# A change to a kernel

A Trainium2 kernel in raw Bass. Each change is traced through the code before it is run; then its result is given, and at the end why.

## The inputs

From the reference program:

~~~python
kernel_name = 'mk_lm_tower_d2_tok_ids768_r4_0a9972'
~~~

The reference program's inputs, by name, type and shape:

~~~text
x: int32 [32, 128]
L0_tok_emb_table: float32 [50257, 192]
L0_tok_ln_gamma: float32 [192]
L0_tok_ln_beta: float32 [192]
L0_attn_w_qkv: float32 [192, 576]
L0_attn_b_qkv: float32 [576]
L0_attn_w_proj: float32 [192, 192]
L0_attn_b_proj: float32 [192]
L0_ffn_Wqk: float32 [192, 384]
L0_ffn_bqk: float32 [384]
L0_ffn_Wv: float32 [3, 192, 64]
L0_ffn_bv: float32 [3, 64]
L0_ffn_conv_w: float32 [64, 1, 3]
L0_ffn_conv_b: float32 [64]
L0_ffn_glob: float32 [4, 64]
L0_ffn_pos_bias: float32 [64, 64]
L0_ffn_Wg1: float32 [192, 32]
L0_ffn_bg1: float32 [32]
L0_ffn_Wg2: float32 [32, 3]
L0_ffn_bg2: float32 [3]
L0_ffn_Wp: float32 [192, 192]
L0_ffn_bp: float32 [192]
L1_attn_ln_w: float32 [192]
L1_attn_w_comp: float32 [192, 128]
L1_attn_w_qkv: float32 [128, 576]
L1_attn_w_reso: float32 [128, 48]
L1_attn_qn_w: float32 [16]
L1_attn_kn_w: float32 [16]
L1_attn_w_outgate: float32 [128, 192]
L1_attn_head_decay: float32 [12]
L1_attn_temperature: float32 [1]
L1_attn_w_proj: float32 [192, 192]
L1_attn_memn_w: float32 [192]
L1_attn_ffn_ln_w: float32 [192]
L1_attn_w1: float32 [192, 512]
L1_attn_w2: float32 [192, 512]
L1_attn_w3: float32 [512, 192]
L1_ffn_ln1_g: float32 [192]
L1_ffn_ln1_b: float32 [192]
L1_ffn_in_proj_w: float32 [576, 192]
L1_ffn_in_proj_b: float32 [576]
L1_ffn_out_proj_w: float32 [192, 192]
L1_ffn_out_proj_b: float32 [192]
L1_ffn_ln2_g: float32 [192]
L1_ffn_ln2_b: float32 [192]
L1_ffn_router_w: float32 [8, 192]
L1_ffn_router_b: float32 [8]
L1_ffn_w1: float32 [8, 192, 768]
L1_ffn_b1: float32 [8, 768]
L1_ffn_w2: float32 [8, 768, 192]
L1_ffn_b2: float32 [8, 192]
~~~

## The kernel

This version passes the check below. Parts that the changes do not touch are left out, as marked.

~~~python
from contextlib import ExitStack
import concourse.bass as bass
import numpy as np
from concourse import mybir
F32 = mybir.dt.float32
BF16 = mybir.dt.bfloat16
I32 = mybir.dt.int32
U32 = mybir.dt.uint32
ALU = mybir.AluOpType
ACT = mybir.ActivationFunctionType
X = mybir.AxisListType.X
RMAX = bass.bass_isa.ReduceOp.max
RADD = bass.bass_isa.ReduceOp.add
P = 128
T = 32
D = 192
C = 96
H = 12
DH = 16
G = 4
NG = T // G
# ... lines 22 to 24 left out
E, FF = 8, 768
# ... lines 26 to 30 left out
def per(g, n, k):
    return g * n + k
class Chain:
    def __init__(self, eng, sem):
        self.eng, self.sem, self.k = eng, sem, 0
    def step(self, ins):
        self.k += 1
        ins.then_inc(self.sem, 1)
        self.eng.wait_ge(self.sem, self.k)
    def clear(self):
        self.eng.sem_clear(self.sem)
        self.k = 0
def table(name):
    pos = np.arange(P, dtype=np.float32)
    if name == "identity":
        return np.eye(P, dtype=np.float32)
# ... lines 47 to 59 left out
    if name == "causal_t":
        return (pos[:, None] <= pos[None, :]).astype(np.float32)
    if name == "count":
        return np.concatenate([np.tile(pos + 1, (P, 1)), (pos + 1)[:, None]], 1).astype(np.float32)
    if name == "select":
        s = np.zeros((P, 3, P), np.float32)
# ... lines 66 to 69 left out
    if name == "rank":
        return np.tile(8.0 - np.arange(E, dtype=np.float32), (P, G)).astype(np.float32)
    raise KeyError(name)
TABLES = {"identity": P, "positions": D, "rotary": 4 * DH // 2, "causal": P, "causal_t": P, "count": P + 1,
          "select": 3 * P, "rank": G * E}
def tower(nc, a, out):
    with ExitStack() as ctx:
        def sb(name, shape, dt=F32):
            return ctx.enter_context(nc.sbuf_tensor(name, shape, dt))
        def sem(name):
            return ctx.enter_context(nc.semaphore(name))
        bank = [ctx.enter_context(nc.psum_tensor(f"bank{i}", [P, 512], F32)) for i in range(8)]
        resid = sb("resid", [P, T * D])
        R1 = sb("R1", [P, 12288])
        R2 = sb("R2", [P, 9216])
        R3 = sb("R3", [P, T * D])
        qk_all = R1[:, :].bitcast(BF16).rearrange("p (o n) -> p o n", o=6)
        xqT_all = R2[:, 0:4096].bitcast(BF16).rearrange("p (c n) -> p c n", c=2)
        vq_all = R2[:, 4096:4096 + T * D // 2].bitcast(BF16)
        ident = sb("ident", [P, P])
        identb = sb("identb", [P, P], BF16)
        pos = sb("pos", [P, D])
        selb = sb("selb", [P, 3, P], BF16)
        ones_m128 = sb("ones_m128", [P, P], BF16)
        mhalf = sb("mhalf", [P, 96])
        gam = sb("gam", [P, D])
        bet = sb("bet", [P, D])
# ... lines 97 to 101 left out
        def work(n, dt=F32, fresh=False):
            if fresh:
                used[0] = 0
            words = n if dt in (F32, I32, U32) else (n + 1) // 2
            at = used[0]
            used[0] += words
            assert used[0] <= 9984, used[0]
            w = WK[:, at:at + words]
            return w if dt == F32 else w.bitcast(dt)
        wq32 = work(2 * 768, fresh=True).rearrange("p (c n) -> p c n", c=2)
        wv32 = work(2 * D).rearrange("p (c n) -> p c n", c=2)
        wp32 = work(2 * D).rearrange("p (c n) -> p c n", c=2)
        wtmp = work(2 * 768).rearrange("p (c n) -> p c n", c=2)
        wq = sb("wq", [P, 2, 768], BF16)
        wv = sb("wv", [P, 2, D], BF16)
# ... lines 117 to 126 stand in the diff
        idt = sb("idt", [32, P], I32)
        ids = sb("ids", [P, T], I32)
        s_load = sem("s_load")
# ... lines 130 to 140 stand in the diff
        def load(eng, dst, src, s=None):
            eng.dma_start(dst, src).then_inc(s_load if s is None else s, 16)
            if s is None:
                first_loads.append(1)
        AP = a
        def rows(name):
            return AP[name].partition_broadcast(P)
        def halves(name):
            return AP[name].rearrange("(c p) n -> p c n", c=2)
        def tiles(x):
            return x.rearrange("p (t d) -> p t d", d=D)
# ... lines 152 to 170 stand in the diff
        xqT = work(2 * N, BF16).rearrange("p (c n) -> p c n", c=2)
        tq = work(6 * N).rearrange("p (o n) -> p o n", o=6)
        tv = work(G * D)
        tv2 = work(G * D)
        qks = work(6 * N, BF16).rearrange("p (o n) -> p o n", o=6)
        vqs = work(G * D, BF16)
        qkn = work(6 * N, BF16).rearrange("p (o n) -> p o n", o=6)
        ex = tq[:, 0:2, :]
        pq = tq[:, 2:5, :].rearrange("p a n -> p (a n)").bitcast(BF16).rearrange("p (b n) -> p b n", b=8)
        flat = fx[:, :, :].rearrange("p t d -> p (t d)")
        pt = [flat[:, 0:256].bitcast(BF16), flat[:, 256:512].bitcast(BF16)]
        ptT = [flat[:, 512:768].bitcast(BF16), tv2[:, 384:640].bitcast(BF16)]
# ... lines 183 to 185 left out
        amx = sb("amx", [P, 4])
        gmx = sb("gmx", [P, 4])
# ... lines 188 to 191 left out
        neg_all = sb("neg_all", [P, T * H])
        sum_all = sb("sum_all", [P, T * H])
        rsum_all = sb("rsum_all", [P, T * H])
        aug_all = sb("aug_all", [P, T * H])
        a_xq, a_xTp, a_xT, a_qkp, a_qk, a_vp, a_v = [sem(n) for n in ("a_xq", "a_xTp", "a_xT", "a_qkp", "a_qk", "a_vp", "a_v")]
        b_sc, b_xT, b_qkp, b_qk, b_vp, b_vq, b_store = [sem(n) for n in (
            "b_sc", "b_xT", "b_qkp", "b_qk", "b_vp", "b_vq", "b_store")]
        b_sp, b_bias, b_exp, b_sum = [sem(n) for n in ("b_sp", "b_bias", "b_exp", "b_sum")]
        b_cur, b_vst = sem("b_cur"), sem("b_vst")
        c_c, c_ln, c_qk, c_pt, c_ptTp, c_ptT, c_sp, c_e, c_p, c_op, c_o = [sem(n) for n in (
            "c_c", "c_ln", "c_qk", "c_pt", "c_ptTp", "c_ptT", "c_sp", "c_e", "c_p", "c_op", "c_o")]
        e_oq, e_oTp, e_oT, e_pp, e_h = [sem(n) for n in ("e_oq", "e_oTp", "e_oT", "e_pp", "e_h")]
        s_att = sem("s_att")
        def group(x, g, w):
# ... lines 206 to 233 stand in the diff
                ch.step(nc.vector.tensor_scalar(fx, tiles(R3[:, bass.ds(n * (G * D), G * D)]), col(RX), MAGIC, ALU.mult,
                                                ALU.add))
                nc.vector.tensor_scalar(xq, fx, MAGIC, None, ALU.subtract).then_inc(a_xq, 1)
            def turn_a(g, last=False):
                for o in range(6):
                    v.wait_ge(a_qk, per(g, 6, o + 1))
                    nc.vector.tensor_reduce(amax[:, bass.ds(g + (8 + 8 * o), 1)], tq[:, o, :], X, ALU.max, **absmax)
                    if o == 1 and not last:
                        quantise(g + 1)
                for b in range(2):
                    v.wait_ge(a_vp, per(g, 2, b + 1))
                    ins = nc.vector.scalar_tensor_tensor(
                        out=tiles(tv[:, 2 * b * D:2 * (b + 1) * D]), in0=pair_of_tiles((7, 0)[b]), scalar=col(XW),
                        in1=bvb[:, :].unsqueeze(1).to_broadcast([P, 2, D]), op0=ALU.mult, op1=ALU.add)
                ins.then_inc(a_v, 1)
                v.wait_ge(a_v, per(g, 1, 1))
                ch.step(nc.vector.tensor_reduce(amax[:, bass.ds(g + 56, 1)], tv, X, ALU.max, **absmax))
                ch.clear()
            quantise(0)
            ch.clear()
            with v.Fori(0, NG - 1) as g:
                turn_a(g)
            turn_a(NG - 1, True)
            ch.step(nc.vector.tensor_reduce(amx[:, 0:3:2], amax[:, 8:56].rearrange("p (a n) -> p a n", a=2), X, ALU.max))
            ch.step(nc.vector.tensor_copy(amx[:, 1:2], amx[:, 2:3]))
            nc.vector.tensor_reduce(amx[:, 2:3], amax[:, 56:64], X, ALU.max).then_inc(s_amx, 1)
            v.wait_ge(s_gmx, 2)
            scales(v, ch, SQ, 3)
            ch.step(nc.vector.tensor_tensor(col(XWQ), col(XW), col(RQ), ALU.mult))
            ch.step(nc.vector.tensor_tensor(col(XWK), col(XW), col(RK), ALU.mult))
            ch.step(nc.vector.scalar_tensor_tensor(out=col(SS), in0=col(SQ), scalar=DH ** -0.5, in1=col(SK),
                                                   op0=ALU.mult, op1=ALU.mult))
            ch.step(nc.vector.reciprocal(col(RSS), col(SS)))
            ch.step(nc.vector.tensor_scalar(bqs[:, 0:3], bqk[:, 0:3], col(RQ), None, ALU.mult))
            ch.step(nc.vector.tensor_scalar(bqs[:, 3:6], bqk[:, 3:6], col(RK), None, ALU.mult))
            nc.vector.memset(sums[:, :], 0.0).then_inc(b_sc, 1)
            v.wait_ge(b_sc, 1)
            ch.clear()
            def part(k, n):
                if k < 2:
                    v.wait_ge(b_vp, per(n, 2, k + 1))
                    ch.step(nc.vector.scalar_tensor_tensor(
                        out=tiles(tv[:, 2 * k * D:2 * (k + 1) * D]), in0=pair_of_tiles(4 + k), scalar=col(XW),
                        in1=bvb[:, :].unsqueeze(1).to_broadcast([P, 2, D]), op0=ALU.mult, op1=ALU.add))
                    if k == 1:
                        ch.step(nc.vector.tensor_scalar(tv2, tv, col(RV), MAGIC, ALU.mult, ALU.add))
                        nc.vector.tensor_scalar(vqs, tv2, MAGIC, None, ALU.subtract).then_inc(b_vq, 1)
                    return
                v.wait_ge(b_qkp, per(n, 6, k - 1))
                ch.step(nc.vector.tensor_scalar(tq[:, k - 2, :], bank[4 + k % 4][:, :], col((XWQ, XWK)[(k - 2) // 3]),
                                                bqs[:, k - 2:k - 1], ALU.mult, ALU.add))
                nc.vector.tensor_scalar(qkn[:, k - 2, :], tq[:, k - 2, :], MAGIC, MAGIC, ALU.add,
                                        ALU.subtract).then_inc(b_qk, 1)
            def turn_b(g, n):
# ... lines 288 to 295 left out
                for u in range(16):
                    if g is not None:
# ... lines 298 to 300 left out
                        nc.vector.tensor_scalar(nbias[:, u, :], neg[:, u, :], col(SS), None, ALU.mult).then_inc(b_bias, 1)
# ... lines 302 to 317 left out
            nc.vector.tensor_reduce(amx[:, 0:1], rsum_all[:, :], X, ALU.max).then_inc(s_amx, 1)
            v.wait_ge(s_gmx, 3)
# ... lines 320 to 323 left out
            nc.vector.tensor_scalar(rsum_all[:, :], rsum_all[:, :], amx[:, 1:2], None, ALU.mult).then_inc(c_c, 1)
# ... lines 325 to 332 left out
            def prepare(n, h):
# ... lines 334 to 341 left out
                nc.vector.tensor_copy(vqb[h], vq_all[:, bass.ds(n * (G * D), G * D)]).then_inc(c_qk, 1)
            def out_of(n, i):
# ... lines 344 to 346 left out
                nc.vector.tensor_scalar(R3[:, bass.ds(n * (G * D) + i * D, D)], ps, col(AV), None, ALU.mult).then_inc(c_o, 1)
            def turn_c(n, h, last=False):
# ... lines 349 to 361 left out
                ch.step(nc.vector.memset(amx[:, 0:1], 0.0))
            prepare(0, 0)
            for n in range(2):
                nc.vector.memset(amx[:, n:n + 1], 0.0).then_inc(c_o, 1)
            v.wait_ge(c_o, 2)
            ch.clear()
            with v.Fori(0, NG // 2 - 1) as g:
                for h in range(2):
                    turn_c(g * 2 + h, h)
                ch.clear()
            turn_c(NG - 2, 0)
            turn_c(NG - 1, 1, True)
            ch.step(nc.vector.tensor_reduce(amx[:, 0:1], amax[:, 0:T], X, ALU.max))
            nc.vector.tensor_scalar(amx[:, 0:1], amx[:, 0:1], col(AV), None, ALU.mult).then_inc(s_amx, 1)
            v.wait_ge(s_gmx, 4)
            scales(v, ch, SO, 1)
            nc.vector.tensor_tensor(col(OW), col(SO), col(SP_), ALU.mult).then_inc(s_att, 1)
            v.wait_ge(s_att, 1)
            ch.clear()
            def quantise_out(n):
                ch.step(nc.vector.tensor_scalar(fx, tiles(R3[:, bass.ds(n * (G * D), G * D)]), col(RO), MAGIC, ALU.mult,
                                                ALU.add))
                nc.vector.tensor_scalar(xq, fx, MAGIC, None, ALU.subtract).then_inc(e_oq, 1)
            def turn_e(g, last=False):
# ... lines 386 to 388 left out
                for b in range(2):
                    v.wait_ge(e_pp, per(g, 2, b + 1))
                    r2 = tiles(resid[:, bass.ds(g * (G * D) + 2 * b * D, 2 * D)])
                    t2 = tiles(tv[:, 2 * b * D:2 * (b + 1) * D])
                    ch.step(nc.vector.scalar_tensor_tensor(out=t2, in0=pair_of_tiles(1 + b), scalar=col(OW), in1=r2,
                                                           op0=ALU.mult, op1=ALU.add))
                    ins = nc.vector.tensor_tensor(r2, t2, bprojb[:, :].unsqueeze(1).to_broadcast([P, 2, D]), ALU.add)
                ins.then_inc(e_h, 1)
                ch.step(nc.vector.memset(amx[:, 0:1], 0.0))
                ch.clear()
            quantise_out(0)
            ch.step(nc.vector.memset(amx[:, 0:1], 0.0))
            ch.clear()
            with v.Fori(0, NG - 1) as g:
                turn_e(g)
            turn_e(NG - 1, True)
            vector_rest(v, ch)
        def pool_attn(pool):
# ... lines 407 to 413 stand in the diff
                nc.gpsimd.tensor_copy(vq_all[:, bass.ds(n * (G * D), G * D)], vqs).then_inc(b_vst, 1)
            def keep_qk(g):
                pool.wait_ge(b_cur, per(g, 1, 1))
                nc.gpsimd.tensor_copy(qk_all[:, :, bass.ds(g * N, N)], qks).then_inc(b_store, 1)
            keep_v(0)
            with pool.Fori(0, NG - 1) as g:
                keep_qk(g)
                keep_v(g + 1)
            keep_qk(NG - 1)
            reduce(3, 1)
            reduce(4, 1)
            pool_rest(pool)
        def tensor_attn(pe):
            bank0b = bank[0][:, :].bitcast(BF16)
            bank7b = bank[7][:, :].bitcast(BF16)
            pe.wait_ge(s_const, 3)
            pe.wait_ge(s_wqz, 1)
            def turn_a(g):
                for c in range(2):
                    for i in range(G):
                        mm = nc.tensor.transpose(bank0b[0:C, c * N + i * P:c * N + (i + 1) * P],
                                                 xq[:, i, c * C:(c + 1) * C], identb[:, :])
# ... lines 436 to 451 left out
            with pe.Fori(0, NG - 1) as g:
# ... lines 453 to 560 left out
        def scalar_attn(act):
            act.wait_ge(s_wqz, 1)
            with act.Fori(0, NG) as g:
                act.wait_ge(a_xTp, per(g, 1, 1))
                src = bank[0][0:C, :].bitcast(BF16).rearrange("p (c n) -> p c n", c=2)
                nc.scalar.activation(xqT[0:C], src, ACT.Copy).then_inc(a_xT, 1)
                nc.scalar.activation(xqT_all[0:C, :, bass.ds(g * N, N)], src, ACT.Copy).then_inc(a_xT, 1)
                for o in range(6):
                    act.wait_ge(a_qkp, per(g, 6, o + 1))
                    nc.scalar.activation(tq[:, o, :], bank[1 + o][:, :], ACT.Identity, bias=bqk[:, o:o + 1],
                                         scale=col(XW)).then_inc(a_qk, 1)
            act.wait_ge(b_sc, 1)
            with act.Fori(0, NG) as g:
# ... lines 574 to 581 left out
                nc.scalar.activation(group(sum_all, g, 48), sums[:, :], ACT.Copy).then_inc(b_sum, 1)
# ... lines 583 to 585 left out
            def take_terms(n, h):
                act.wait_ge(c_ptTp, per(n, 1, 1))
                nc.scalar.activation(ptT[h], bank[7][:, :].bitcast(BF16)[:, 0:N], ACT.Copy).then_inc(c_ptT, 1)
            def turn_c(n, h, last=False):
                for u in range(16):
# ... lines 591 to 593 left out
                    nc.scalar.activation(ex[:, u % 2, 0:384], bank[u % 4][:, 0:384], ACT.Exp,
                                         scale=col(SS)).then_inc(c_e, 1)
# ... lines 596 to 603 left out
            with act.Fori(0, NG) as g:
                act.wait_ge(e_oTp, per(g, 1, 1))
                nc.scalar.activation(xqT[0:C], bank[0][0:C, :].bitcast(BF16).rearrange("p (c n) -> p c n", c=2),
                                     ACT.Copy).then_inc(e_oT, 1)
# ... lines 608 to 610 left out
        XY = mybir.AxisListType.XY
# ... lines 612 to 645 left out
        s_wf, s_wm, s_pad = [sem(n) for n in ("s_wf", "s_wm", "s_pad")]
        def load_rows(sp, sm, pairs):
            for dst, src in pairs:
                sp.dma_start(dst, src, allow_slow_non_contiguous=True).then_inc(sm, 16)
# ... lines 650 to 683 left out
        for dst, name in ((lw_1b, "L1_attn_w1"), (lw_2b, "L1_attn_w2")):
# ... lines 685 to 698 left out
        for dst, name in ((x_ln2g, "L1_ffn_ln2_g"), (x_ln2b, "L1_ffn_ln2_b")):
            loads_m += [(dst[:, 0:1], column(name, 0, P)), (dst[0:HE, 1:2], column(name, P, HE)),
                        (dst[HE:P, 1:2], column(name, P, HE))]
        for o in range(6):
            for j in range(4):
                at = D * (o // 3) + DH * (4 * (o % 3) + j)
# ... lines 705 to 707 left out
        def sync_late(sp):
            sp.wait_ge(s_att, 1)
            load_rows(sp, s_wf, loads_f + loads_l)
            sp.wait_ge(s_pad, 1)
            sp.dma_start(xs.rearrange("(p r) d -> p r d", p=P), zeros[:, :].unsqueeze(1).to_broadcast([P, XR // P, WID])
                         ).then_inc(s_zero, 16)
            load_rows(sp, s_wm, loads_m)
            sync_x(sp)
# ... lines 716 to 723 left out
        def in_turns(eng, first, second, over=lambda: None):
            with eng.Fori(0, NG) as g:
                alternate(*[first(g, a) for a in streams])
                alternate(*[second(g, a) for a in streams])
                over()
        def in_turns_apart(eng, first, second, over=lambda: None):
            p0, p1 = streams
            alternate(first(0, p0))
            over()
            with eng.Fori(0, NG - 1) as g:
                alternate(first(g, p1), second(g, p0))
                alternate(first(g + 1, p0), second(g, p1))
                over()
            alternate(first(NG - 1, p1), second(NG - 1, p0))
            alternate(second(NG - 1, p1))
            over()
        def in_turns_routed(eng, first, second, routed, over=lambda: None):
            p0, p1 = streams
            alternate(first(0, p0, False))
            over()
            alternate(first(0, p1, False), second(0, p0, False))
            alternate(first(1, p0, True), second(0, p1, False))
            over()
            with eng.Fori(1, NG - 1) as g:
                alternate(first(g, p1, True), second(g, p0, True))
                alternate(first(g + 1, p0, True), second(g, p1, True))
                over()
            alternate(first(NG - 1, p1, True), second(NG - 1, p0, True))
            alternate(second(NG - 1, p1, True), routed(NG, p0))
            over()
            alternate(routed(NG, p1))
            over()
        class Own:
            pass
        streams = [Own(), Own()]
        still = sb("still", [P, 5])
        s_loop = sem("s_loop")
        regions = [Region(WK), Region(R1)]
        def take(n, t=None):
            r = regions[0] if regions[0].at + n <= 9984 else regions[1]
            x = r.take(n)
# ... lines 765 to 771 stand in the diff
        begin = [r.at for r in regions]
        def loop_memory():
            for r, at in zip(regions, begin):
                r.at = at
        def tiles_of(g, a):
            return tiles(resid[:, bass.ds((g * 2 + a.n) * (M * D), M * D)])
        def turn(a, src, b, ready):
            for c in range(2):
                for i in range(M):
                    mm = nc.tensor.transpose(a.bank[b][0:C, c * NM + i * P:c * NM + (i + 1) * P],
                                             src[:, i, c * C:(c + 1) * C], ident[:, :])
            mm.then_inc(ready, 1)
        def take_turned(a, b, dst, ready, scale=None, bias=None):
            if scale is None:
                nc.scalar.activation(dst[0:C], chunks2(a.bank[b][0:C, :]), ACT.Copy).then_inc(ready, 1)
                return
            for c in range(2):
                kw = {} if bias is None else {"bias": bias[0:C, c:c + 1]}
                ins = nc.scalar.activation(dst[0:C, c, :], a.bank[b][0:C, c * NM:(c + 1) * NM], ACT.Identity,
                                           scale=scale[0:C, c:c + 1], **kw)
            ins.then_inc(ready, 1)
        def turn_doubled(a, src, b, ready):
            for i in range(M):
                w = slice(NM + i * P, NM + (i + 1) * P)
                nc.tensor.transpose(a.bank[b][:, i * P:(i + 1) * P], src[:, i, 0:P], ident[:, :])
                for n in range(2):
                    mm = nc.tensor.matmul(a.bank[b][HE * n:HE * (n + 1), w], src[:, i, P:D], ident[:, :], start=True, stop=True)
            mm.then_inc(ready, 1)
        def take_doubled(a, b, dst, ready, scale):
            for c in range(2):
                ins = nc.scalar.activation(dst[:, c, :], a.bank[b][:, c * NM:(c + 1) * NM], ACT.Identity, scale=scale[:, c:c + 1])
# ... lines 803 to 813 left out
        def wide(x, n=M):
            return x.unsqueeze(1).to_broadcast([P, n, D])
        def two(a, b):
            return tiles(a.bank[b][:, 0:M * D])
        def variances(v, ch, a, f, src):
            for i in range(M):
                ins = nc.vector.bn_stats(a.st[:, i, :], src[:, i, :])
# ... lines 821 to 824 left out
            nc.vector.tensor_scalar(a.ve[:, 0:M], a.mv[:, :, 1], 1e-5, None, ALU.add).then_inc(f.var, 1)
        def normalised(v, a, f, src, dst, at):
            v.wait_ge(f.root, at)
# ... lines 828 to 835 left out
        def mean_squares(v, a, f, at):
            v.wait_ge(f.squared, at)
            nc.vector.tensor_scalar(a.ve[:, 0:M], a.mv[:, :, 0], 1.0 / D, 1e-6, ALU.mult, ALU.add).then_inc(f.var, 1)
        def roots(pool, a, f, at, n=M):
            pool.wait_ge(f.var, at)
            nc.gpsimd.tensor_tensor(a.rs[:, 0:n], a.ve[:, 0:n], mhalf[:, 0:n], ALU.pow).then_inc(f.root, 1)
# ... lines 842 to 844 left out
        def loop_ends(v):
            for a in streams:
                for s in a.sems:
                    v.sem_clear(s)
            nc.vector.memset(amx[:, :], 0.0).then_inc(s_loop, 1)
# ... lines 850 to 860 left out
        def f_signals(a):
            s = Own()
            s.var, s.root, s.x, s.xTp, s.xT, s.qk_p, s.qk, s.v_p, s.v, s.gate_in, \
                s.gate_exp, s.conv, s.scores, s.rowmax, s.exp, s.scaled, s.turned_p, s.turned, s.y_p, s.y, \
                s.proj_p = a.sems[0:21]
# ... lines 866 to 873 left out
        def vector_f_1(v, ch, g, a, f):
# ... lines 875 to 887 left out
            nc.vector.tensor_tensor(a.vv, a.bank[2][:, 0:M * VG].rearrange("p (t n) -> p t n", t=M),
                                    fb_vg.unsqueeze(1).to_broadcast([P, M, VG]), ALU.add).then_inc(f.v, 1)
# ... lines 890 to 898 left out
            nc.vector.tensor_tensor(a.gt, a.gt, over_e(a.m4), ALU.subtract).then_inc(f.gate_in, 1)
        def vector_f_2(v, ch, g, a, f):
            for i in range(M):
# ... lines 902 to 908 left out
                nc.vector.tensor_reduce(a.nm[:, i, :], a.s[:, i], X, ALU.max, negate=True).then_inc(f.rowmax, 1)
# ... lines 910 to 1003 left out
        def scalar_f_1(act, g, a, f):
# ... lines 1005 to 1008 left out
            for o in range(2):
                ins = nc.scalar.activation(a.qkT[:, o, :], a.bank[3][:, o * NM:(o + 1) * NM], ACT.Identity,
                                           bias=fb_qk[:, o:o + 1])
# ... lines 1012 to 1014 left out
            for o in range(2):
                ins = nc.scalar.activation(a.qkT[:, 2 + o, 0:P], a.bank[1][:, o * P:(o + 1) * P], ACT.Identity,
                                           bias=fb_qk[:, 2 + o:3 + o])
# ... lines 1018 to 1020 left out
        def scalar_f_2(act, g, a, f):
# ... lines 1022 to 1031 left out
            for i in range(M):
                act.wait_ge(f.turned_p, per(g, M, i + 1))
                nc.scalar.activation(a.pt[:, i], a.bank[2 * i][:, 0:384].rearrange("p (e n) -> p e n", e=TE),
                                     ACT.Copy).then_inc(f.turned, 1)
            for i in range(M):
# ... lines 1037 to 1039 left out
                nc.scalar.activation(a.y[half, 2, :], a.bank[2 * i + 1][half, P:2 * P], ACT.Copy).then_inc(f.y, 1)
        def vector_rest(v, ch):
# ... lines 1042 to 1044 left out
            nc.vector.memset(mhalf[:, :], -0.5).then_inc(s_pad, 1)
            v.wait_ge(s_pad, 1)
            nc.vector.memset(amx[:, :], 0.0).then_inc(s_loop, 1)
# ... lines 1048 to 1122 left out
        l_s0, l_s1 = sem("l_s0"), sem("l_s1")
        def l_signals(a):
            s = Own()
            s.var, s.root, s.x, s.squared, s.xr, s.xT_p, s.xT, s.lat_p, s.lat, s.cat_p, s.cat, s.gates, s.gate_in, \
                s.gate_t, s.features_in, s.features_exp, s.value, s.pads, s.slots_p, s.slots, s.qk_p, s.decayed, \
                s.oT_p, s.oT, s.out_p, s.out, s.proj_p, s.ffn_in, s.hid_p, s.silu, s.hid, s.ffn_p, \
                s.gate_s, s.slots_v = a.sems[0:34]
# ... lines 1130 to 1177 left out
        def norm_stats(v, ch, g, a, f, eps):
# ... lines 1179 to 1185 left out
            nc.vector.scalar_tensor_tensor(out=a.ve[:, M:2 * M], in0=a.ve[:, 0:M], scalar=eps, in1=a.mv[:, :, 1],
                                           op0=ALU.mult, op1=ALU.add).then_inc(f.var, 1)
# ... lines 1188 to 1196 left out
        def vector_l_1(v, ch, g, a, f):
# ... lines 1198 to 1221 left out
            nc.vector.tensor_tensor(a.z, a.sg[:, :, :, 1], a.sg[:, :, :, 3], ALU.subtract).then_inc(f.gate_in, 1)
# ... lines 1223 to 1249 left out
            nc.vector.tensor_tensor(a.va[:, :, :, 0:DH], a.r.rearrange("p t (h d) -> p t h d", d=DH),
                                    a.z.unsqueeze(3).to_broadcast([P, M, H, DH]), ALU.mult).then_inc(f.value, 1)
# ... lines 1252 to 1381 left out
        def scalar_l_setup(act):
            nc.scalar.activation(l_ld, l_hd, ACT.Exp, scale=-1.0).then_inc(l_s1, 1)
# ... lines 1384 to 1391 left out
        def scalar_l_1(act, g, a, f):
# ... lines 1393 to 1397 left out
            for i in range(M):
# ... lines 1399 to 1401 left out
                nc.scalar.activation(a.qk[:, i * 384:(i + 1) * 384], q[:, 0:384], ACT.Copy).then_inc(f.cat, 1)
# ... lines 1403 to 1411 left out
            nc.scalar.activation(a.z2, a.z, ACT.Sin, scale=float(np.pi / 4)).then_inc(f.gate_s, 1)
# ... lines 1413 to 1419 left out
            for i in range(M):
                act.wait_ge(f.slots_p, per(g, M, i + 1))
                nc.scalar.activation(a.ts[:, i, 0:3, :], a.bank[2 * i][:, 0:384].rearrange("p (k n) -> p k n", k=3),
                                     ACT.Copy).then_inc(f.slots, 1)
            yield
            act.wait_ge(f.gate_in, per(g, 2, 2))
            nc.scalar.activation(a.z, a.pz, ACT.Tanh, scale=0.125).then_inc(f.gate_t, 1)
            for i in range(M):
                act.wait_ge(f.oT_p, per(g, M, i + 1))
                nc.scalar.activation(a.ts[:, i, 0:3, :], a.bank[i][:, 0:384].rearrange("p (k n) -> p k n", k=3),
                                     ACT.Copy).then_inc(f.oT, 1)
# ... lines 1431 to 1464 left out
        def m_signals(a):
            s = Own()
            s.var, s.root, s.x, s.xT_p, s.xT, s.qk_p, s.qk, s.v_p, s.v, s.scores, s.rowmax, s.top_p, s.topped, \
                s.scoresT, s.exp, s.oT_p, s.oT, s.pv_p, s.out, s.T2_p, s.T2, s.proj_p, s.ffn_in, s.T3_p, s.T3, \
                s.router_p, s.r_lg, s.r_eg, s.r_sel, s.r_pos_p, s.r_pos, s.r_dst = a.sems[0:32]
            return s
        def vector_m(v, ch):
# ... lines 1472 to 1485 left out
            nc.vector.memset(amx[:, :], 0.0).then_inc(s_loop, 1)
# ... lines 1487 to 1497 left out
        def vector_m_1(v, ch, g, a, f, prev):
# ... lines 1499 to 1505 left out
            nc.vector.scalar_tensor_tensor(out=a.ve[:, M:2 * M], in0=a.ve[:, 0:M], scalar=1e-5, in1=a.mv[:, :, 1],
                                           op0=ALU.mult, op1=ALU.add).then_inc(f.var, 1)
# ... lines 1508 to 1536 left out
        def vector_m_2(v, ch, g, a, f, prev):
            for i in range(M):
# ... lines 1539 to 1541 left out
                nc.vector.tensor_tensor(heads(a.m_ao[:, i, :]), ps[:, :, 0:DH],
                                        a.m_den[:, i, :].unsqueeze(2).to_broadcast([P, H, DH]), ALU.mult).then_inc(f.out, 1)
# ... lines 1544 to 1555 left out
            nc.vector.tensor_tensor(a.r_lg, a.r_lg, over_e8(a.r_max), ALU.subtract).then_inc(f.r_lg, 1)
# ... lines 1557 to 1576 left out
        def placed(v, ch, g, a, f):
# ... lines 1578 to 1585 left out
            nc.vector.tensor_tensor(a.r_dest, a.bank[0][:, 384:384 + M * E].rearrange("p (t e) -> p t e", t=M),
                                    r_base.unsqueeze(1).to_broadcast([P, M, E]), ALU.add).then_inc(f.r_pos, 1)
# ... lines 1588 to 1609 left out
        def send(pool, g, a, f):
# ... lines 1611 to 1617 left out
            pair = g * 2 + (a.n - 2)
            pool.dma_start(acc[bass.ds(pair * (M * P), M * P), :].rearrange("(t p) d -> p t d", p=P),
                           tiles(resid[:, bass.ds(pair * (M * D), M * D)])).then_inc(x_sc[a.n], 16)
# ... lines 1621 to 1700 left out
        def positions(pe, g, a, f):
            pe.wait_ge(f.r_sel, per(g, 2, -1))
            at = a.bank[0][:, 384:384 + M * E]
            nc.tensor.matmul(at, l_tri, a.r_sel.rearrange("p t e -> p (t e)"), start=True, stop=False)
            nc.tensor.matmul(at, r_ones, a.r_run.rearrange("p t e -> p (t e)"), start=False, stop=True).then_inc(f.r_pos_p, 1)
# ... lines 1706 to 1708 left out
        def scalar_m_1(act, g, a, f, prev):
# ... lines 1710 to 1712 left out
            for n, o in enumerate((4, 5, 0, 1, 2, 3)):
# ... lines 1714 to 1716 left out
                ins = nc.scalar.activation(a.m_qk[:, o, :], a.bank[1 + o // 2][:, (o % 2) * NM:(o % 2 + 1) * NM], ACT.Identity,
                                           bias=mb_qk[:, o:o + 1], **kw)
# ... lines 1719 to 1724 left out
        def m_take_out(act, g, a, f, i):
            act.wait_ge(f.oT_p, per(g, M, i + 1))
            nc.scalar.activation(a.m_e[:, i, 0, :], a.bank[i][:, 0:384], ACT.Copy).then_inc(f.oT, 1)
# ... lines 1728 to 1774 left out
        x_sel_r, x_pos_p, x_read, x_dup, x_turned, x_xT, x_up, x_gelu, x_dn, x_out, x_add, x_end_st, s_zero = [
            sem("x_" + n) for n in ("sel", "pos_p", "read", "dup", "turned", "xT", "up", "gelu", "dn", "out", "add", "end_st",
                                    "zero")]
        x_w, x_x = [[sem(f"x_{n}{b}") for b in range(B3)] for n in ("w", "x")]
        x_sc = [sem(f"x_sc{b}") for b in range(2)]
        def vector_x(v, ch):
            nc.vector.memset(amx[:, :], 0.0).then_inc(x_sel_r, 1)
# ... lines 1782 to 1804 left out
            nc.vector.memset(amx[:, :], 0.0).then_inc(x_out, 1)
# ... lines 1806 to 1849 left out
        def sync_x(sp):
            def load_weights(g, h):
# ... lines 1852 to 1855 left out
                for dst, src in ((xw_1a[h], w1[:, 0:P, :].rearrange("a p n -> p (a n)")),
# ... lines 1857 to 1861 left out
                    sp.dma_start(dst, src, allow_slow_non_contiguous=True).then_inc(x_w[h], 16)
# ... lines 1863 to 1866 left out
            sp.wait_ge(x_read, 1)
            for h in range(B3):
                load_weights(0, h)
                if h == 0:
                    sp.wait_ge(x_sc[0], 80 * NG)
                    sp.wait_ge(x_sc[1], 80 * NG)
                load_rows_of(0, h)
            with sp.Fori(0, TURNS - 1) as g:
                for h in range(B3):
                    sp.wait_ge(x_out, per(g, B3, h + 2))
                    load_weights(g + 1, h)
                    load_rows_of(g + 1, h)
            sp.wait_ge(x_add, 32 * NX)
            flat = lambda x: x.rearrange("r d -> (r d)").rearrange("(p n) -> p n", p=P)
            sp.dma_start(flat(out.rearrange("t p d -> (t p) d")), flat(acc[0:T * P, :])).then_inc(x_end_st, 16)
            sp.wait_ge(x_end_st, 16)
        def tensor_x(pe):
# ... lines 1884 to 1921 left out
            def group_of(g, h, more, first=False):
                up(g, h, 0, first)
# ... lines 1924 to 1933 left out
            with pe.Fori(1, TURNS - 1) as g:
# ... lines 1935 to 1938 left out
        def scalar_x(act):
            def take_rows(g, h):
                act.wait_ge(x_turned, per(g, B3, h + 1))
                for c in range(2):
                    ins = nc.scalar.activation(x_T[h][:, c, :], bank[6][:, c * NR:(c + 1) * NR], ACT.Identity,
                                               scale=x_ln2g[:, c:c + 1], bias=x_ln2b[:, c:c + 1])
                ins.then_inc(x_xT, 1)
            def group_of(g, h, more):
                for p in range(PAIRS):
                    act.wait_ge(x_up, per(g, B3 * PAIRS, h * PAIRS + p + 1))
                    for n in range(2):
                        q = p + PAIRS * n
                        ins = nc.scalar.activation(x_hid[q], bank[(0, 2, 0)[p] + n][:, 0:NR], ACT.Gelu,
                                                   bias=xb_1[h][:, q:q + 1])
                    ins.then_inc(x_gelu, 1)
                    if p == 1 and more:
                        take_rows(*((g, h + 1) if h < B3 - 1 else (g + 1, 0)))
            take_rows(0, 0)
            with act.Fori(0, TURNS - 1) as g:
                for h in range(B3):
                    group_of(g, h, True)
            for h in range(B3):
                group_of(TURNS - 1, h, h < B3 - 1)
        block = ctx.enter_context(nc.Block())
        @block.sync
        def _(sp):
            load(sp, idl[:, :], AP["x"], s_ids)
            load(sp, ident[:, :], AP["identity"])
            load(sp, pos[:, :], AP["positions"])
            load(sp, gam[:, :], rows("L0_tok_ln_gamma"))
            load(sp, bet[:, :], rows("L0_tok_ln_beta"))
            load(sp, bprojb[:, :], rows("L0_attn_b_proj"))
            load(sp, bvb[:, :], AP["L0_attn_b_qkv"][2 * D:3 * D].partition_broadcast(P))
            load(sp, wv32[0:C], halves("L0_attn_w_qkv")[:, :, 2 * D:3 * D])
            load(sp, wp32[0:C], halves("L0_attn_w_proj"))
            sp.wait_ge(s_wfree, 1)
            for c in range(2):
                for qk in range(2):
                    dst = wq32[0:C, c, 384 * qk:384 * qk + 384].rearrange("p (h s) -> p h s", s=32)[:, :, 0:DH]
                    src = AP["L0_attn_w_qkv"][C * c:C * c + C, D * qk:D * qk + D].rearrange("p (h s) -> p h s", s=DH)
                    load(sp, dst, src)
            for o in range(6):
                for j in range(4):
                    at = D * (o // 3) + DH * (4 * (o % 3) + j)
                    load(sp, bqk[32 * j:32 * j + DH, o:o + 1],
                         AP["L0_attn_b_qkv"][at:at + DH].rearrange("(n a) -> n a", a=1))
            load(sp, wtmp[:, 0, 0:3 * P], AP["select"])
            sync_rest(sp)
        @block.vector
        def _(v):
            ch = Chain(v, c_v)
            nc.vector.memset(wq32, 0.0)
            nc.vector.memset(bqk[:, :], 0.0).then_inc(s_wfree, 1)
            nc.vector.memset(mhalf[:, :], -0.5).then_inc(s_const, 1)
            nc.vector.memset(amax[:, :], 0.0)
            nc.vector.memset(ones_m128[:, :], -SHIFT).then_inc(s_const, 1)
            v.wait_ge(s_ids, 16)
            ch.step(nc.vector.transpose(idt[:, :], idl[:, :]))
# ... lines 1997 to 2059 stand in the diff
    import concourse.bacc as bacc
    from concourse.bass_utils import run_bass_kernel_spmd as run
    nc = bacc.Bacc("TRN2", target_bir_lowering=False, num_devices=1)
    arrays, aps = {}, {}
    for name, given in inputs.items():
        x = np.asarray(given)
        if name in _TURNED:
            x = x.T
        if name == "L1_ffn_b1":
            x = x.reshape(E, FC, P).transpose(2, 0, 1).reshape(P, E * FC)
        x = np.ascontiguousarray(x)
        arrays[f"in_{name}"] = x
# ... lines 2072 to 2076 left out
    out = nc.dram_tensor("out_0", (T, P, D), F32, kind="ExternalOutput").ap()
    tower(nc, aps, out)
    return run(nc, [arrays], core_ids=[0]).results[0]["out_0"]
~~~

## The check

Each version is built for the chip and then run in the instruction-level simulator with its race detector on. The run must end, and the outputs must be finite and agree with the reference within bounds. A version can fail by a data race, a semaphore race, a deadlock, NaN or inf, wrong values, a read of memory that it has not written, or a refusal by the build. The simulator fills memory that was never written with NaN and refuses most reads of bytes that still belong to an earlier tile.

## Change 1, to the kernel above

~~~diff
--- before.py
+++ after.py
@@ -117,10 +117,12 @@
         wp = sb("wp", [P, 2, D], BF16)
         amax = sb("amax", [P, 64])
         sc = sb("sc", [P, 64])
-        st2 = sb("st2", [P, 2, G, 6])
-        mv2 = sb("mv2", [P, 2, G, 2])
-        ve2 = sb("ve2", [P, 2, G])
-        rs2 = sb("rs2", [P, 2, G])
+        st2 = sb("st2", [P, 4, G, 6])
+        mv2 = sb("mv2", [P, 4, G, 2])
+        ve2 = sb("ve2", [P, 4, G])
+        rs2 = sb("rs2", [P, 4, G])
+        less_mean = sb("less_mean", [P, 2, G])
+        shift2 = sb("shift2", [P, 2, G])
         xg = [work(G * D).rearrange("p (t d) -> p t d", t=G) for _ in range(2)]
         yg = [work(G * D).rearrange("p (t d) -> p t d", t=G) for _ in range(2)]
         idl = sb("idl", [32, P], I32)
@@ -130,11 +132,12 @@
         s_ids = sem("s_ids")
         s_wfree = sem("s_wfree")
         s_idx = sem("s_idx")
-        s_gather = sem("s_gather")
+        s_gather = [sem(f"s_gather{g}") for g in range(3)]
         s_const = sem("s_const")
         c_v = sem("c_v")
-        n0_var, n0_rstd, n0_emb, n0_norm, n0_kept = [sem("n0_" + n) for n in ("var", "rstd", "emb", "norm", "kept")]
-        s_emb = sem("s_emb")
+        n1_var, n1_rstd, n2_var, n2_rstd, n2_shift, n2_norm = [sem(n) for n in (
+            "n1_var", "n1_rstd", "n2_var", "n2_rstd", "n2_shift", "n2_norm")]
+        s_wmx, s_gwx = sem("s_wmx"), sem("s_gwx")
         s_amx, s_gmx = sem("s_amx"), sem("s_gmx")
         s_wqz = sem("s_wqz")
         first_loads = []
@@ -152,19 +155,40 @@
         SX, RX, SW, RW, SP_, RP, SQ, RQ, SK, RK, SV, RV, XW, XWQ, XWK, SS, RSS, SA, AV, SO, RO, OW = range(22)
         def col(i, n=1):
             return sc[:, i:i + n]
-        def group_stats(v, ch, h, src, eps):
+        def rows_of(x, g):
+            return tiles(x[:, g * G * D:(g + 1) * G * D])
+        def group_stats(ch, h, src):
             for i in range(G):
                 ins = nc.vector.bn_stats(st2[:, h, i, :], src[:, i, :])
             ch.step(ins)
             for i in range(G):
                 ins = nc.vector.bn_aggr(mv2[:, h, i, :], st2[:, h, i, :])
             ch.step(ins)
-            nc.vector.tensor_scalar(ve2[:, h, :], mv2[:, h, :, 1], eps, None, ALU.add).then_inc(n0_var, 1)
-        def group_norm(h, src, dst):
+        def vector_embedded(v, ch, g):
+            v.wait_ge(s_gather[g % 3], 16 * G * (g // 3 + 1))
+            ch.step(nc.vector.scalar_tensor_tensor(
+                out=xg[g % 2], in0=rows_of(resid, g), scalar=float(np.float32(np.sqrt(D))),
+                in1=pos[:, :].unsqueeze(1).to_broadcast([P, G, D]), op0=ALU.mult, op1=ALU.add))
+            group_stats(ch, g % 2, xg[g % 2])
+            nc.vector.tensor_scalar(ve2[:, g % 2, :], mv2[:, g % 2, :, 1], 1e-12, None, ALU.add).then_inc(n1_var, 1)
+        def vector_normed(v, ch, g):
+            h, r4 = g % 2, rows_of(resid, g)
             for i in range(G):
-                ins = nc.vector.tensor_scalar(dst[:, i, :], src[:, i, :], mv2[:, h, i, 0:1], rs2[:, h, i:i + 1], ALU.subtract,
-                                              ALU.mult)
-            return ins
+                ins = nc.vector.scalar_tensor_tensor(out=yg[h][:, i, :], in0=xg[h][:, i, :], scalar=mv2[:, h, i, 0:1],
+                                                     in1=gam[:, :], op0=ALU.subtract, op1=ALU.mult)
+            ch.step(ins)
+            v.wait_ge(n1_rstd, g + 1)
+            for i in range(G):
+                ins = nc.vector.scalar_tensor_tensor(out=r4[:, i, :], in0=yg[h][:, i, :], scalar=rs2[:, h, i:i + 1],
+                                                     in1=bet[:, :], op0=ALU.mult, op1=ALU.add)
+            ch.step(ins)
+            group_stats(ch, 2 + h, r4)
+            nc.vector.tensor_scalar(less_mean[:, h, :], mv2[:, 2 + h, :, 0], -1.0, None, ALU.mult)
+            nc.vector.tensor_scalar(ve2[:, 2 + h, :], mv2[:, 2 + h, :, 1], 1e-5, None, ALU.add).then_inc(n2_var, 1)
+        def vector_topped(v, g):
+            v.wait_ge(n2_norm, g + 1)
+            return nc.vector.tensor_reduce(amax[:, g:g + 1], rows_of(R3, g), mybir.AxisListType.XY, ALU.max,
+                                           apply_absolute_value=True)
         n_first = 8 + 4 + 24 + 1
         fx = work(G * D, fresh=True).rearrange("p (t d) -> p t d", t=G)
         xq = work(G * D, BF16).rearrange("p (t d) -> p t d", t=G)
@@ -206,28 +230,33 @@
             return x[:, bass.ds(g * w, w)]
         def pair_of_tiles(b):
             return bank[b][:, 0:2 * D].rearrange("p (t d) -> p t d", d=D)
-        def scales(v, ch, at, n):
+        def scales(v, ch, at, n, first=0):
             pairs = sc[:, at:at + 2 * n].rearrange("p (n e) -> p n e", e=2)
-            ch.step(nc.vector.tensor_scalar(pairs[:, :, 0], gmx[:, 0:n], float(np.float32(1) / np.float32(127)), 1e-8,
+            ch.step(nc.vector.tensor_scalar(pairs[:, :, 0], gmx[:, first:first + n], float(np.float32(1) / np.float32(127)), 1e-8,
                                             ALU.mult, ALU.max))
             ch.step(nc.vector.reciprocal(pairs[:, :, 1], pairs[:, :, 0]))
-        def vector_attn(v, ch):
+        def vector_weight_tops(v, ch):
             absmax = dict(apply_absolute_value=True)
             XY = mybir.AxisListType.XY
-            v.wait_ge(s_emb, NG)
             ch.step(nc.vector.memset(amx[:, :], 0.0))
-            ch.step(nc.vector.tensor_reduce(amx[:, 0:1], amax[:, 0:NG], X, ALU.max))
             ch.step(nc.vector.tensor_reduce(amx[0:C, 1:2], wq32[0:C], XY, ALU.max, **absmax))
             ch.step(nc.vector.tensor_reduce(amx[0:C, 3:4], wv32[0:C], XY, ALU.max, **absmax))
             ch.step(nc.vector.tensor_tensor(amx[0:C, 1:2], amx[0:C, 1:2], amx[0:C, 3:4], ALU.max))
-            nc.vector.tensor_reduce(amx[0:C, 2:3], wp32[0:C], XY, ALU.max, **absmax).then_inc(s_amx, 1)
-            v.wait_ge(s_gmx, 1)
-            scales(v, ch, SX, 3)
-            ch.step(nc.vector.tensor_tensor(col(XW), col(SX), col(SW), ALU.mult))
+            nc.vector.tensor_reduce(amx[0:C, 2:3], wp32[0:C], XY, ALU.max, **absmax).then_inc(s_wmx, 1)
+        def vector_weights(v, ch):
+            v.wait_ge(s_gwx, 1)
+            scales(v, ch, SW, 2, 1)
             for dst, src, r in ((wq, wq32, RW), (wv, wv32, RW), (wp, wp32, RP)):
                 w = src.shape[2]
                 ch.step(nc.vector.tensor_scalar(wtmp[0:C, :, 0:w], src[0:C], sc[0:C, r:r + 1], MAGIC, ALU.mult, ALU.add))
                 ch.step(nc.vector.tensor_scalar(dst[0:C], wtmp[0:C, :, 0:w], MAGIC, None, ALU.subtract))
+        def vector_attn(v, ch):
+            absmax = dict(apply_absolute_value=True)
+            XY = mybir.AxisListType.XY
+            nc.vector.tensor_reduce(amx[:, 0:1], amax[:, 0:NG], X, ALU.max).then_inc(s_amx, 1)
+            v.wait_ge(s_gmx, 1)
+            scales(v, ch, SX, 1)
+            ch.step(nc.vector.tensor_tensor(col(XW), col(SX), col(SW), ALU.mult))
             nc.vector.memset(nbias[:, :, :], 0.0).then_inc(s_wqz, 1)
             ch.clear()
             def quantise(n):
@@ -407,7 +436,7 @@
             def reduce(n, cols):
                 pool.wait_ge(s_amx, n)
                 nc.gpsimd.partition_all_reduce(gmx[:, 0:cols], amx[:, 0:cols], P, RMAX).then_inc(s_gmx, 1)
-            reduce(1, 3)
+            reduce(1, 1)
             reduce(2, 3)
             def keep_v(n):
                 pool.wait_ge(b_vq, per(n, 1, 1))
@@ -765,7 +794,7 @@
             return x if t is None else x.rearrange("p (t d) -> p t d", t=t)
         for n, a in enumerate(streams):
             a.n, a.bank = n, bank[4 * n:4 * n + 4]
-            a.sems = [sem(f"pair{n}_{i}") for i in range(36)]
+            a.sems = [sem(f"pair{n}_{i}") for i in range(34)]
             a.hs, a.x, a.xr, a.sq = take(M * D, M), take(M * D, M), take(M * D, M), take(M * D, M)
             a.xT = chunks2(take(2 * NM))
             a.st, a.mv, a.ve, a.rs = take(6 * M, M), take(2 * M, M), take(24 * M), take(24 * M)
@@ -1997,63 +2026,65 @@
             for b in range(4):
                 ins = nc.vector.tensor_copy(ids[32 * b:32 * b + 32, :], idt[:, 32 * b:32 * b + 32])
             ins.then_inc(s_idx, 1)
-            v.wait_ge(s_load, 16 * n_first)
-            nc.vector.tensor_copy(selb[:, :, :], wtmp[:, 0, 0:3 * P].rearrange("p (k n) -> p k n", k=3))
-            nc.vector.tensor_copy(identb[:, :], ident[:, :]).then_inc(s_const, 1)
-            v.wait_ge(s_gather, 16 * T)
+            for k in range(NG + 2):
+                if k < NG:
+                    vector_embedded(v, ch, k)
+                if k == 2:
+                    v.wait_ge(s_load, 16 * n_first)
+                    nc.vector.tensor_copy(selb[:, :, :], wtmp[:, 0, 0:3 * P].rearrange("p (k n) -> p k n", k=3))
+                    nc.vector.tensor_copy(identb[:, :], ident[:, :]).then_inc(s_const, 1)
+                    vector_weight_tops(v, ch)
+                if k >= 2:
+                    ch.step(vector_topped(v, k - 2))
+                if 1 <= k <= NG:
+                    vector_normed(v, ch, k - 1)
+                if k == 4:
+                    vector_weights(v, ch)
             ch.clear()
-            wide_row = lambda x: x[:, :].unsqueeze(1).to_broadcast([P, G, D])
-            with v.Fori(0, NG // 2) as g:
-                for h in range(2):
-                    r4 = tiles(resid[:, bass.ds(g * (2 * G * D) + h * G * D, G * D)])
-                    ch.step(nc.vector.scalar_tensor_tensor(out=xg[h], in0=r4, scalar=float(np.float32(np.sqrt(D))),
-                                                           in1=wide_row(pos), op0=ALU.mult, op1=ALU.add))
-                    group_stats(v, ch, h, xg[h], 1e-12)
-                for h in range(2):
-                    v.wait_ge(n0_rstd, per(g, 4, h + 1))
-                    ch.step(group_norm(h, xg[h], yg[h]))
-                    ch.step(nc.vector.tensor_tensor(xg[h], yg[h], wide_row(gam), ALU.mult))
-                    nc.vector.tensor_tensor(yg[h], xg[h], wide_row(bet), ALU.add).then_inc(n0_emb, 1)
-                    v.wait_ge(n0_emb, per(g, 2, h + 1))
-                    group_stats(v, ch, h, yg[h], 1e-5)
-                for h in range(2):
-                    v.wait_ge(n0_rstd, per(g, 4, 3 + h))
-                    group_norm(h, yg[h], xg[h]).then_inc(n0_norm, 1)
-                    v.wait_ge(n0_norm, per(g, 2, h + 1))
-                    nc.vector.tensor_reduce(amax[:, bass.ds(g * 2 + h, 1)], xg[h], mybir.AxisListType.XY, ALU.max,
-                                            apply_absolute_value=True).then_inc(s_emb, 1)
-                v.wait_ge(n0_kept, per(g, 4, 4))
-                ch.step(nc.vector.memset(mv2[:, 0, 0:1, :], 0.0))
-                ch.clear()
             vector_attn(v, ch)
         @block.gpsimd
         def _(pool):
             pool.wait_ge(s_idx, 1)
-            for t in range(T):
+            def gather(t):
                 pool.indirect_dma_start(out=resid[:, t * D:(t + 1) * D], out_offset=None,
                                         in_=AP["L0_tok_emb_table"],
                                         in_offset=bass.IndirectOffsetOnAxis(ap=ids[:, t:t + 1].bitcast(U32), axis=0)
-                                        ).then_inc(s_gather, 16)
+                                        ).then_inc(s_gather[t // G % 3], 16)
+            for t in range(2 * G):
+                gather(t)
             pool.wait_ge(s_const, 1)
-            with pool.Fori(0, NG // 2) as g:
-                for n in range(4):
-                    pool.wait_ge(n0_var, per(g, 4, n + 1))
-                    nc.gpsimd.tensor_tensor(rs2[:, n % 2, :], ve2[:, n % 2, :], mhalf[:, 0:G], ALU.pow).then_inc(n0_rstd, 1)
+            for k in range(NG + 1):
+                if k < NG - 2:
+                    gather((k + 2) * G)
+                    gather((k + 2) * G + 1)
+                if k < NG:
+                    pool.wait_ge(n1_var, k + 1)
+                    nc.gpsimd.tensor_tensor(rs2[:, k % 2, :], ve2[:, k % 2, :], mhalf[:, 0:G], ALU.pow).then_inc(n1_rstd, 1)
+                if k == 3:
+                    pool.wait_ge(s_wmx, 1)
+                    nc.gpsimd.partition_all_reduce(gmx[:, 1:3], amx[:, 1:3], P, RMAX).then_inc(s_gwx, 1)
+                if k < NG - 2:
+                    gather((k + 2) * G + 2)
+                    gather((k + 2) * G + 3)
+                if k >= 1:
+                    g, h = k - 1, (k - 1) % 2
+                    pool.wait_ge(n2_var, g + 1)
+                    nc.gpsimd.tensor_tensor(rs2[:, 2 + h, :], ve2[:, 2 + h, :], mhalf[:, 0:G], ALU.pow).then_inc(n2_rstd, 1)
+                    pool.wait_ge(n2_rstd, g + 1)
+                    nc.gpsimd.tensor_tensor(shift2[:, h, :], less_mean[:, h, :], rs2[:, 2 + h, :],
+                                            ALU.mult).then_inc(n2_shift, 1)
             pool_attn(pool)
         @block.tensor
         def _(pe):
             tensor_attn(pe)
         @block.scalar
         def _(act):
-            with act.Fori(0, NG // 2) as g:
-                for h in range(2):
-                    act.wait_ge(n0_emb, per(g, 2, h + 1))
-                    nc.scalar.activation(tiles(resid[:, bass.ds(g * (2 * G * D) + h * G * D, G * D)]), yg[h],
-                                         ACT.Copy).then_inc(n0_kept, 1)
-                for h in range(2):
-                    act.wait_ge(n0_norm, per(g, 2, h + 1))
-                    nc.scalar.activation(tiles(R3[:, bass.ds(g * (2 * G * D) + h * G * D, G * D)]), xg[h],
-                                         ACT.Copy).then_inc(n0_kept, 1)
+            for g in range(NG):
+                act.wait_ge(n2_shift, g + 1)
+                for i in range(G):
+                    ins = nc.scalar.activation(rows_of(R3, g)[:, i, :], rows_of(resid, g)[:, i, :], ACT.Identity,
+                                               bias=shift2[:, g % 2, i:i + 1], scale=rs2[:, 2 + g % 2, i:i + 1])
+                ins.then_inc(n2_norm, 1)
             scalar_attn(act)
 _TURNED = ["L1_ffn_in_proj_w", "L1_ffn_out_proj_w", "L1_ffn_router_w"]
 def kernel(**inputs):
~~~

### Trace

1. Hunks in order.
   - Scratch: `st2`, `mv2`, `ve2`, `rs2` go from 2 to 4 slots; `less_mean` and `shift2` are new.
   - Semaphores: `s_gather` becomes three. The `n0_*` set and `s_emb` go; `n1_var`, `n1_rstd`, `n2_var`, `n2_rstd`, `n2_shift`, `n2_norm`, `s_wmx`, `s_gwx` arrive.
   - Helpers: `vector_embedded`, `vector_normed` and `vector_topped` replace `group_norm`; `group_stats` loses its increment.
   - `scales` gains `first`; weight maxima and weight quantising leave `vector_attn` for `vector_weight_tops` and `vector_weights`.
   - Pool: `reduce(1, 3)` becomes `reduce(1, 1)`.
   - `a.sems` goes from 36 to 34 per stream.
   - Main bodies: the vector loop is unrolled with k = 0..9, and `v.wait_ge(s_load, 16 * n_first)` moves from before the loop to k == 2. Pool interleaves gathers with powers. Act writes R3 with scale and bias.

2. Semaphore totals. Removed: 1 + 5 + 1 + 4 (two streams, two each) = 11. Added: 3 + 6 + 2 = 11. The printed unpackings use `a.sems[0:21]`, `[0:34]` and `[0:32]`, and `l_signals` names 34, so 34 suffices. SBUF grows by 96 words, 384 bytes per partition; much of the allocation is left out, so no total can be formed.

3. Gathers. Can a wait on `s_gather[g % 3]` be met by the wrong increments? Groups 0 and 1 are issued first. Group k+2 is issued in Pool's turn k, for k = 0..5. Group 3 shares semaphore 0 with group 0 and is issued at k = 1, after Pool's turn 0 passed `pool.wait_ge(n1_var, k + 1)`, that is n1_var >= 1. That increment follows the vector's `v.wait_ge(s_gather[g % 3], 16 * G * (g // 3 + 1))` = 64 for group 0. Group 6 is issued at k = 4, after n1_var >= 4, which follows group 3's wait for 128. Group 7 at k = 5 follows n1_var >= 5, hence group 4. Each wait takes the full total of the four DMAs then counted, so partial counts from two groups never mix.

4. Waits for deadlock. Vector at k = 1 runs embedded(1), then normed(0), which needs n1_rstd 1 from Pool turn 0. Pool turn 0 needs n1_var 1, from vector k = 0. Pool turn 1 needs n1_var 2 and then n2_var 1, both given by vector k = 1, and yields n2_shift 1. Act then gives n2_norm 1, which topped(0) at k = 2 takes. Pool turn 3 needs `s_wmx`, given at vector k = 2; vector k = 4 needs `s_gwx`, given in Pool turn 3. At the end topped(7) at k = 9 needs Pool turn 8's shift after normed(7) at k = 8. The chain always moves forward.

5. Reuse of two-slot buffers. Is `rs2[:, 0]` overwritten for group 2 while group 0 is read? Pool waits for n1_var 3, which vector increments at k = 2; normed(0) ran at k = 1 and its last readers ended in `ch.step`. For slot 2+h, normed(2) at k = 3 comes after topped(1), which waited for n2_norm 2, so Act has finished groups 0 and 1 and Pool has read `less_mean`. Overwriting `less_mean`, `ve2[:, 2+h]` and then `rs2[:, 2+h]` and `shift2[:, h]` is covered by that same wait. `ve2[:, k % 2]` at k = 2 is covered by the n1_rstd 1 wait at k = 1.

6. Producers of the new names. `less_mean` is written just before `ve2[:, 2 + h, :]`, whose increment releases Pool. The Trainium skill's PSUM page describes the VectorE queue as strict FIFO, and updates attached to an engine instruction fire at its completion, so that increment covers the earlier write on the same engine. `shift2` is read by Act after n2_shift, and Pool waits on `n2_rstd` before reading `rs2`, as the eight cores require. Act's `resid` read follows r4's `ch.step` and n2_var.

7. The moved wait. Which operands arrive on `s_load`? The sync block issues `load(sp, pos[:, :], AP["positions"])`, then `gam` and `bet`, all without a private semaphore, so they count on `s_load`. Formerly `v.wait_ge(s_load, 16 * n_first)` (37 loads, 592) stood before every use. Now the loop begins at k = 0 with `vector_embedded(v, ch, 0)`, which has `in1=pos[:, :].unsqueeze(1).to_broadcast([P, G, D])`. At k = 1, `vector_normed(v, ch, 0)` reads `in1=gam[:, :]` and `in1=bet[:, :]`. The `s_load` wait stands only under `if k == 2:`, and there after embedded(2).

8. Could an earlier wait stand in for it? Before k = 0 the vector waits only on `s_ids` (16), its own chain, and `s_gather[0]` (64). `s_ids` is raised by the `idl` load alone, which is issued before `pos`. `s_gather[0]` is raised by Pool's indirect DMAs, which depend on `s_idx`, itself derived from `s_ids`. Neither passes through completion of `pos`.

9. Would queue order help? `ident` and `pos` follow `idl` on the sync queue, so even FIFO completion would let `idl` finish with `pos` outstanding. The skill's DMA page states that completion is not FIFO per issuing engine and that the completion semaphore is the ordering a kernel author has. At k = 1 the waits add `n1_rstd`, from Pool, which never waits on `s_load`; hence `gam` and `bet` are unordered too. The printed lines from `v.wait_ge(s_ids, 16)` into the hunk are contiguous, so no left-out line holds a wait.

10. What form does it take? The DMA write of `pos` [128, 192] and the vector read of the same bytes have no happens-before path on any schedule. In time, the gathers start after the transpose, the copies and Pool's descriptor work, so `pos` may well have landed; the values could then be right, yet the pair stays unordered for the race detector. A late landing would mean a read of unwritten bytes.

11. Weights. `vector_weight_tops` at k = 2 reads `wq32`, `wv32` and `wp32` after the `s_load` wait, and `selb` is copied out of `wtmp` before `vector_weights` overwrites it at k = 4. `scales(v, ch, SW, 2, 1)` uses gmx columns 1 and 2 for SW and SP_, which matches amx columns 1 and 2. XW comes after SX in `vector_attn`. Pool's reduce over columns 1:3 and the later one over column 0 touch distinct columns.

12. Ranking. The pipeline's new semaphores, slots and weight path hold up. The fault met first is the read of `pos` at k = 0 while its load is covered by no wait, followed by `gam` and `bet` at k = 1. It is certain as an ordering fault on every schedule, whereas reading unwritten bytes depends on timing. The forecast is a data race between the sync-queue loads and the vector reads.

Verdict before the run: it fails with a data race (chance of passing: 5 in 100).

### Result

The version failed with a data race.

~~~text
RaceCondition: Single-core race (core 0)
READ(pos) without proper synchronization with prior op WRITE(pos) that updates s_load to 32, but this READ only waited on s_load >= 0. The prior op is SDMA packets on HWDGE queue of SP (qSPDynamicHW) engines 0,1,2,3,4,5,6,7,8,9,10,11,12,13,14,15 (#2 on engine 0).
Prior Instruction I-54 :  SP DMACopy out=[dt.float32@pos_set:[[192, 128], [1, 192]]] in=[dt.float32@in_positions_set:[[192, 128], [1, 192]]] queue=qSPDynamicHW mode=Copy oob_is_err=True cce_op=AluOpType.bypass single_packet=False ant_dge_precooked=True  update:S[s_load]+=16
Current Instruction I-561 : DVE TensorScalarPtr wait:S[s_gather0]>=64 out=[dt.float32@WK_set+3840:[[9984, 128], [1, 768]]] in=[dt.float32@resid_set:[[6144, 128], [1, 768]], 13.856406211853027, dt.float32@pos_set:[[192, 128], [0, 4], [1, 192]]] op0=AluOpType.mult reverse0=False op1=AluOpType.add reverse1=False apply_transpose=False is_tensor_scalar_addr=False is_scalar_tensor_tensor=True is_tensor_tensor_scan=False negate_second_output=False  update:S[c_v]++1
~~~

## Trying a fix

Step 7 found this fault and steps 8 and 9 ruled out cover. I-561 is the read of `pos` after only `s_gather0` >= 64, while I-54 takes `s_load` to 32. A repair must order `pos`, `gam` and `bet`; holding later loads makes `s_load` >= 64 identify the first four without another semaphore.

~~~diff
--- before.py
+++ after.py
@@ -1997,4 +1997,5 @@
             load(sp, gam[:, :], rows("L0_tok_ln_gamma"))
             load(sp, bet[:, :], rows("L0_tok_ln_beta"))
+            sp.wait_ge(s_load, 16 * 4)
             load(sp, bprojb[:, :], rows("L0_attn_b_proj"))
             load(sp, bvb[:, :], AP["L0_attn_b_qkv"][2 * D:3 * D].partition_broadcast(P))
@@ -2027,4 +2028,5 @@
                 ins = nc.vector.tensor_copy(ids[32 * b:32 * b + 32, :], idt[:, 32 * b:32 * b + 32])
             ins.then_inc(s_idx, 1)
+            v.wait_ge(s_load, 16 * 4)
             for k in range(NG + 2):
                 if k < NG:
~~~

`ident`, `pos`, `gam` and `bet` alone can raise `s_load` to 64, since every later load is issued after the sync wait for that count. Their increments are therefore ordered after the counted ones. The total stays 592, so `n_first` stands, and neither wait depends on vector progress. The remaining risk is a second ordering fault in the new pipeline or in left-out code; a pass is the likelier outcome. Chance of passing: 88 in 100.

The patched version passed the check.

The run confirms that the printed race is gone and that none hid behind it in the simulator; the patched version was not run on a chip. The fault is cured, with more order than needed: the loads from `bprojb` on wait for four landings, and embedding group 0 also waits for `ident`, `gam` and `bet`. A semaphore of their own for the three operands would spare the wait on the sync queue and the wait for `ident`; embedding group 0 would still wait for `gam` and `bet` unless `pos` had one to itself. The cause's "after only `s_gather0` >= 64" is too narrow: `v.wait_ge(s_ids, 16)` precedes it.

## Why change 1 failed

The rule, from the DMA page of the Trainium skill, is that only the completion semaphore's full count shows that data has landed. Before the change, the wait for all 37 loads stood ahead of the loop and protected `pos`, `gam` and `bet` alike.

A chip has nothing that orders the pair either, so it could read stale bytes there; how often, given the gathers that come first, is not run.

The trace in hindsight. The forecast was right, and steps 7 to 9 decided it.

One reason in step 6 is false: the eight cores do not require Pool's wait on `n2_rstd`. Both Pool instructions cover the same partitions from partition 0, so each core reads back only what it wrote itself; the hazard on the GPSIMD skill page needs a different core's partitions. The step's conclusion stands. The recounts hold: 11 semaphores against 11, 384 bytes, 37 loads for 592, and gather group 6 after a wait for 128.

The patched version keeps the gathers, slots and weight path that steps 3 to 6 and 11 closed, and passes in the simulator. The `gam` and `bet` races of step 7 were not reached by the message, but the repair covers both. The late landing in step 10 is not run.

To carry over. When a bulk wait on load completions is moved later so that work can start sooner, list every operand of the work now ahead of it that a DMA fills, and find for each a wait whose count cannot be reached before that load has landed.
